# A change to a kernel

A Trainium2 kernel in raw Bass. Each change is traced through the code before it is run; then its result is given, and at the end why.

## The inputs

The reference program's inputs, by name, type and shape:

~~~text
L0_attn_hidden: float32 [4, 512, 256]
L0_attn_time_decay: float32 [256]
L0_attn_time_first: float32 [256]
L0_attn_time_mix_key: float32 [1, 1, 256]
L0_attn_time_mix_value: float32 [1, 1, 256]
L0_attn_time_mix_receptance: float32 [1, 1, 256]
L0_attn_Wk: float32 [256, 256]
L0_attn_Wv: float32 [256, 256]
L0_attn_Wr: float32 [256, 256]
L0_attn_Wo: float32 [256, 256]
L0_ffn_w_router: float32 [16, 256]
L0_ffn_w_gate: float32 [16, 256, 256]
L0_ffn_w_up: float32 [16, 256, 256]
L0_ffn_w_down: float32 [16, 256, 256]
~~~

## The kernel

This version passes the check below. Parts that the changes do not touch are left out, as marked.

~~~python
import concourse.bass as bass
from concourse import mybir
from contextlib import ExitStack
BATCH, SEQ, D = 4, 512, 256
E, TOPK = 16, 4
P = 128
C = D // P
TOK = BATCH * SEQ
T = TOK // P
TB = SEQ // P
ROWS = TOK * TOPK
OUTER = 4
NEED = ROWS // P // 2
PAIRS = NEED // OUTER
BLOCKS = -(-(E - 1) // 4)
NP = NEED + 2 * BLOCKS
NT = 2 * NP
HALF = PAIRS // C
LN_EPS = 1e-5
NEG_INF = -1e38
assert OUTER * PAIRS == NEED and PAIRS % 2 == 0 and HALF == 4 and C == 2 and BATCH == OUTER
def rwkv_times_moe(nc, x_in, vec_in, wkT_in, wvT_in, wrT_in, woT_in, wrouT_in, wg_in, wu_in, wd_in, out):
    f32, i32 = mybir.dt.float32, mybir.dt.int32
    f16 = mybir.dt.float16
    ALU = mybir.AluOpType
    ACT = mybir.ActivationFunctionType
    X = mybir.AxisListType.X
    xn_rows = nc.dram_tensor("xn_rows", [TOK, D], f32, kind="Internal").ap()
    y_rows = nc.dram_tensor("y_rows", [ROWS, D], f32, kind="Internal").ap()
# ... lines 30 to 35 left out
    with ctx:
        def sb(name, shape, dt=f32):
            return ctx.enter_context(nc.sbuf_tensor(name, shape, dt))
        def sem(name):
            return ctx.enter_context(nc.semaphore(name))
# ... lines 41 to 43 left out
        kT = sb("kT", [P, C, TOK])
        vT = sb("vT", [P, C, TOK])
        rT = sb("rT", [P, C, TOK])
        woT = sb("woT", [P, C, D])
        ident = sb("ident", [P, P])
        vec = sb("vec", [P, 5 * C])
# ... lines 50 to 60 left out
        XNT = C * BATCH * (SEQ + 1)
        MIXN = C * SEQ
        arena = sb("arena", [P, XNT + 5 * MIXN + 3 * C * D])
        at = [0]
        def carve(n):
            at[0] += n
            return arena[:, at[0] - n:at[0]]
        xnT = carve(XNT).rearrange("p (c b s) -> p c b s", c=C, b=BATCH)
        diff = [carve(MIXN).rearrange("p (c s) -> p c s", c=C) for _ in range(2)]
        mix = [carve(MIXN).rearrange("p (c s) -> p c s", c=C) for _ in range(3)]
        wT = [carve(C * D).rearrange("p (c n) -> p c n", c=C) for _ in range(3)]
# ... lines 72 to 81 left out
        ta = carve(SEQ)
        tb = carve(SEQ)
        wrou = sb("wrou", [P, C, E])
        lgT = [kT[0:E, c, (BATCH - 1) * SEQ:] for c in range(2)]
        x_sb = rT[:, :, :].rearrange("p c (t n) -> p (c t) n", n=D)
        EARLY, LATE = 18, 5
        wdn_flat = wbig[:, 2 * C * E * D:]
        scr_at, scr_end = [C * E * D - (EARLY + LATE) * D], [C * E * D - LATE * D]
        def scratch(*shape):
            n = 1
            for s in shape:
                n *= s
            v = wdn_flat[:, scr_at[0]:scr_at[0] + n]
            scr_at[0] += n
            assert scr_at[0] <= scr_end[0]
            if len(shape) == 1:
                return v
            names = "abc"[:len(shape)]
            return v.rearrange(f"p ({' '.join(names)}) -> p {' '.join(names)}", **dict(zip(names, shape)))
        stats = scratch(T, 6)
        mv = scratch(T, 2)
        veps, rstd, nbias = (scratch(T) for _ in range(3))
        mhalf = scratch(TB)
        rmax, rsum, rinv, cgt = (scratch(T) for _ in range(4))
        z, gt, eq, pre, keep = (scratch(T, E) for _ in range(5))
        pos = z
        totT, incl, excl, cmp = (scratch(E, T) for _ in range(4))
        ntile, tstart, ones16 = (scratch(E) for _ in range(3))
        m8 = scratch(T, 8)
        prod = scratch(T, TOPK * E)
        pos4 = scratch(T, TOPK)
        posi, ptilei, prowi = (scratch(T * TOPK).bitcast(i32) for _ in range(3))
        jrow = scratch(T)
        srow = scratch(TOPK)
        upper, ones = scratch(P), scratch(P)
        tdiag, tcol, ended = scratch(E)[0:E], scratch(1)[0:E], scratch(NT)[0:E]
        scr_at[0], scr_end[0] = C * E * D - LATE * D, C * E * D
        prob, sel, slot = (scratch(T, E) for _ in range(3))
        wsum, winv = (scratch(T) for _ in range(2))
        ptile, prow = (scratch(T, TOPK) for _ in range(2))
        val = scratch(2, T)
        iota_row = scratch(P)
        iota16 = scratch(P // 2).bitcast(f16)
        padv = scratch(1)
        padt = scratch(NT)
        endi, endp = scratch(TOPK)[0:1].bitcast(i32), scratch(2, TOPK - 1)[0:1].bitcast(i32)
        tend = scratch(E)
        dve_slots = lambda t: 2 + t % 2
        RING = 4
        ohA = sb("ohA", [P, RING, TOPK, NT], f16)
        ohB = sb("ohB", [P, RING, TOPK, P], f16)
        eqs = sb("eqs", [P, T, TOPK * E])
        late_prod = ohB[:, :, :, :].rearrange("p r s n -> p (r s n)").bitcast(f32).rearrange("p (t n) -> p t n", t=T)
        wsel = ohA[:, :, :, :].rearrange("p r s n -> p (r s n)").bitcast(f32)[:, 0:T * E].rearrange("p (t n) -> p t n", t=T)
        coef = ohA[:, :, :, :].rearrange("p r s n -> p (r s n)").bitcast(f32)[:, T * E:2 * T * E].rearrange("p (t n) -> p t n", t=T)
        signed, token, odd, high = (sb(name, [P, NT]) for name in ("signed", "token", "odd", "high"))
        y4 = wbig[:, 0:T * TOPK * D].rearrange("p (s t n) -> p t s n", t=T, s=TOPK)
        acc = wbig[:, T * TOPK * D:T * (TOPK + 1) * D].rearrange("p (t n) -> p t n", t=T)
        assert (TOPK - 1) * T * D <= (E - TOPK + 1) * 2 * C * D and T * TOPK * D <= 2 * C * E * D
        xre = [kT[:, n % C, (n // C) * SEQ:(n // C + 1) * SEQ].rearrange("p (t n) -> p t n", n=D) for n in range(T // 2)]
        ps = ctx.enter_context(nc.psum_tensor("ps", [P, 8, 512], f32))
        B_XT, B_G, B_HT, B_Y, B_R = 0, 1, 5, 6, 7
        XN_BANK = [(B_XT, B_Y), (B_HT, B_G + 3)]
        S_BANK = [B_G, B_G + 1, B_G + 2, B_G + 3, B_R, B_XT, B_HT, B_Y]
        FRONT, BACK = range(5), range(5, T // 2)
        logits = ps[:, B_R, 0:T * E].rearrange("p (t e) -> p t e", t=T)
        prefix = ps[:, B_Y, 0:T * E].rearrange("p (t e) -> p t e", t=T)
        totals = ps[:, B_Y, T * E:2 * T * E].rearrange("p (t e) -> p e t", t=T)
        table = [ps[:, B_HT, 0:NT], ps[:, B_XT, 0:NT]]
        x_in_s = [sem(f"x_in{b}") for b in range(BATCH)]
        small_in = sem("small_in")
        wgu_in, wdn_in = sem("wgu_in"), sem("wdn_in")
        xn_stored = sem("xn_stored")
        consts = sem("consts")
        N_CONSTS = 13
        var_ready, rstd_ready, nbias_ready = sem("var_ready"), sem("rstd_ready"), sem("nbias_ready")
        rmul_ready, rmix_ready = sem("rmul_ready"), sem("rmix_ready")
        vmul_ready, vmix_ready = sem("vmul_ready"), sem("vmix_ready")
# ... lines 160 to 163 left out
        diff_ready, mix_ready = sem("diff_ready"), sem("mix_ready")
        decay_ready = sem("decay_ready")
        proj_psum, proj_out = sem("proj_psum"), sem("proj_out")
        lgt_psum, lgt_ready = sem("lgt_psum"), sem("lgt_ready")
        logits_ready, z_ready, ez_ready = sem("logits_ready"), sem("z_ready"), sem("ez_ready")
        sel_ready, count_ready = sem("sel_ready"), sem("count_ready")
        digits_ready = sem("digits_ready")
        ohA_ready, ohB_ready, oh_used = sem("ohA_ready"), sem("ohB_ready"), sem("oh_used")
        slots_known, weights_ready = sem("slots_known"), sem("weights_ready")
# ... lines 173 to 191 left out
        def wait(eng, s, value):
            if not isinstance(value, int) or value > 0:
                eng.wait_ge(s, value)
# ... lines 195 to 204 left out
        def _(sp):
            for b in range(BATCH):
                sp.dma_start(x_sb[:, b * TB:(b + 1) * TB, :], x_v[:, b]).then_inc(x_in_s[b], 16)
            for dst, src in ((vec[:, :], vec_in), (wrou[:, :, :], wrouT_in.rearrange("(c p) n -> p c n", p=P)),
                             (wT[0], wkT_in.rearrange("(c p) n -> p c n", p=P)),
                             (wT[1], wvT_in.rearrange("(c p) n -> p c n", p=P)),
                             (wT[2], wrT_in.rearrange("(c p) n -> p c n", p=P)),
                             (woT[:, :, :], woT_in.rearrange("(c p) n -> p c n", p=P))):
                sp.dma_start(dst, src).then_inc(small_in, 16)
            for b in range(BATCH):
                sp.wait_ge(xn_ready[b], 1)
                sp.dma_start(xn_v[:, b], x_sb[:, b * TB:(b + 1) * TB, :]).then_inc(xn_stored, 16)
            for half, src in ((0, wg_in), (1, wu_in)):
                for c in range(C):
                    sp.dma_start(wgu[:, :, c, half * D:(half + 1) * D],
                                 src.rearrange("e (c p) n -> c p e n", p=P)[c]).then_inc(wgu_in, 16)
            wd_v = wd_in.rearrange("e (c p) n -> c p e n", p=P)
            early_e = C * E - EARLY - LATE
            sp.dma_start(wdn[:, 0, 0:early_e], wd_v[0][:, 0:early_e]).then_inc(wdn_in, 16)
            sp.wait_ge(experts_ready, 1)
            sp.dma_start(wdn[:, 0, early_e:], wd_v[0][:, early_e:]).then_inc(wdn_in, 16)
            sp.dma_start(wdn[:, 1, 0:E - LATE], wd_v[1][:, 0:E - LATE]).then_inc(wdn_in, 16)
            sp.wait_ge(index_ready, 1)
            sp.wait_ge(slots_known, 3)
            sp.wait_ge(weights_ready, 1)
            sp.dma_start(wdn[:, 1, E - LATE:], wd_v[1][:, E - LATE:]).then_inc(wdn_in, 16)
            def reload(b):
                sp.wait_ge(wkv_ready, C * (b + 1))
                for n in range(C * b, C * (b + 1)):
                    sp.dma_start(xre[n], out_order(x_in)[:, 2 * n:2 * n + 2, :]).then_inc(xre_in, 16)
            for b in range(BATCH - 1):
                reload(b)
            counts = [sp.value_load(slot_done[0:1, n:n + 1], min_val=1, max_val=32 * (NP // 2))
                      for n in range(2 * (TOPK - 1))]
            pairs = sp.value_load(used[0:1, 2:3], min_val=NEED, max_val=NP)
            scattered = sp.value_load(used[0:1, 3:4], min_val=16 * NEED, max_val=16 * NP)
            for s in range(TOPK - 1):
                if s == TOPK - 2:
                    reload(BATCH - 1)
                for par in range(2):
                    sp.wait_ge(y_out[par], counts[2 * s + par])
                sp.dma_start(y4[:, :, s, :], y_v[:, :, s, :]).then_inc(y_in[s], 16)
            sp.wait_ge(y_psum, pairs)
            for i in range(2):
                sp.wait_ge(y_out[i], scattered)
            for n in range(T // 2):
                sp.dma_start(y4[:, 2 * n:2 * n + 2, TOPK - 1, :], y_v[:, 2 * n:2 * n + 2, TOPK - 1, :]).then_inc(y_last_in[n], 16)
            for n in range(T // 2):
                sp.wait_ge(res_ready, n + 1)
                sp.dma_start(out_v[:, 2 * n:2 * n + 2, :], acc[:, 2 * n:2 * n + 2, :]).then_inc(out_stored, 16)
            sp.wait_ge(out_stored, 16 * (T // 2))
        @block.gpsimd
        def _(pool):
            done = [0]
            def link(ins):
                done[0] += 1
                ins.then_inc(pool_step, 1)
                pool.wait_ge(pool_step, done[0])
            link(pool.memset(ident[:, :], 0.0))
            pool.affine_select(out=ident[:, :], in_=ident[:, :], compare_op=ALU.not_equal, fill=1.0,
                               base=0, pattern=[[-1, P]], channel_multiplier=1).then_inc(consts, 1)
            pool.memset(mhalf, -0.5).then_inc(consts, 1)
            link(pool.memset(keep, 1.0))
            pool.memset(keep[:, :, 0:1], 0.0).then_inc(consts, 1)
            pool.memset(ones, 1.0).then_inc(consts, 1)
            pool.memset(ones16, 1.0).then_inc(consts, 1)
            link(pool.memset(upper, 1.0))
            pool.affine_select(out=upper, in_=upper, compare_op=ALU.is_gt, fill=0.0,
                               base=0, pattern=[[1, P]], channel_multiplier=-1).then_inc(consts, 1)
            for dst, pattern, base, chan in ((iota_row, [[1, P]], 0, 0), (iota16, [[1, P]], 0, 0), (jrow, [[P, T]], 0, 0),
                                             (srow, [[1, TOPK]], 1, 0), (padv, [[1, 1]], ROWS + 1, 1),
                                             (val[:, 0, :], [[P, T]], 1, 1), (val[:, 1, :], [[-P, T]], -1, -1)):
                pool.iota(dst, pattern, base=base, channel_multiplier=chan,
                          allow_small_or_imprecise_dtypes=True).then_inc(consts, 1)
            pool.wait_ge(consts, N_CONSTS)
            for b in range(BATCH):
                t = slice(b * TB, (b + 1) * TB)
# ... lines 282 to 293 left out
            def add_before(b, w):
                if w == 2:
                    pool.wait_ge(rmul_ready, b + 1)
                    pool.tensor_tensor(mix[2], mix[2], xnT[:, :, b, 0:SEQ], ALU.add).then_inc(rmix_ready, 1)
                else:
                    pool.wait_ge(vmul_ready, b)
                    pool.tensor_tensor(mix[1], mix[1], xnT[:, :, b, 0:SEQ], ALU.add).then_inc(vmix_ready, 1)
# ... lines 301 to 306 left out
            add_before(2, 1)
            pool.wait_ge(digits_ready, 1)
            for t in range(T):
                if t == 2:
                    add_before(2, 2)
                if t == 12:
                    add_before(3, 1)
                if t >= RING:
                    pool.wait_ge(oh_used, t - RING + 1)
                for s in range(dve_slots(t), TOPK):
                    ins = pool.tensor_scalar(ohB[:, t % RING, s], iota_row, prow[:, t, s:s + 1], None, ALU.is_equal)
                ins.then_inc(ohB_ready, 1)
            add_before(3, 2)
            LAG = 4
            pool.wait_ge(index_ready, 1)
            pool.wait_ge(xn_stored, 16 * BATCH)
            def wait_alone(s, value):
                wait(pool, s, value)
                if not isinstance(value, int):
                    pool.sem_inc(pool_turn, 1)
# ... lines 327 to 370 left out
            def add(n, a, b, ready):
                pool.tensor_tensor(acc[:, 2 * n:2 * n + 2, :], a, b, ALU.add).then_inc(ready, 1)
# ... lines 373 to 384 left out
                add(n, acc[:, 2 * n:2 * n + 2, :], xre[n], res_ready)
        @block.scalar
        def _(act):
            def normalise(b):
                act.wait_ge(nbias_ready, b + 1)
                for t in range(b * TB, (b + 1) * TB):
                    ins = nc.scalar.activation(x_sb[:, t, :], x_sb[:, t, :], ACT.Identity,
                                               bias=nbias[:, t:t + 1], scale=rstd[:, t:t + 1])
                ins.then_inc(xn_ready[b], 1)
            def evac_xnt(b):
                for c in range(C):
                    act.wait_ge(xnt_psum, C * b + c + 1)
                    nc.scalar.copy(xnT[:, c, b, 1:SEQ + 1], ps[:, XN_BANK[b % 2][c], :]).then_inc(xnt_ready, 1)
            def scale_diff(b, w):
                act.wait_ge(diff_ready, b + 1)
                if b == 0:
                    act.wait_ge(small_in, 16 * 6)
                wait(act, proj_psum, ((b - 1) * 3 + w + 1) * C)
                for c in range(C):
                    ins = nc.scalar.activation(mix[w][:, c, :], diff[b % 2][:, c, :], ACT.Copy,
                                               scale=vec[:, (2 + w) * C + c:(2 + w) * C + c + 1])
                ins.then_inc(rmul_ready if w == 2 else vmul_ready, 1)
            def evac_lgt(b):
                act.wait_ge(lgt_psum, b + 1)
                wait(act, logits_ready, b - 1)
                nc.scalar.copy(lgT[b % 2], ps[0:E, B_G + b, :]).then_inc(lgt_ready, 1)
            normalise(0)
            normalise(1)
            evac_xnt(0)
            evac_xnt(1)
            evac_lgt(0)
            evac_xnt(2)
            evac_lgt(1)
            evac_xnt(3)
            evac_lgt(2)
            evac_lgt(3)
            scale_diff(0, 2)
            nc.scalar.activation(decay[:, :], vec[:, 0:C], ACT.Exp).then_inc(decay_ready, 1)
            act.wait_ge(z_ready, 1)
            nc.scalar.activation(prob, z, ACT.Exp).then_inc(ez_ready, 1)
            for b in range(BATCH):
                for w in range(3):
# ... lines 427 to 488 left out
        def _(pe):
            def product(dst, lhsT, rhs):
                for c in range(C):
                    ins = nc.tensor.matmul(dst, lhsT(c), rhs(c), start=(c == 0), stop=(c == C - 1))
                return ins
            def transpose_xn(b):
                pe.wait_ge(xn_ready[b], 1)
                for c in range(C):
                    wait(pe, xnt_ready, C * (b - 2) + c + 1)
                    for t in range(TB):
                        ins = nc.tensor.transpose(ps[:, XN_BANK[b % 2][c], t * P:(t + 1) * P],
                                                  x_sb[:, b * TB + t, c * P:(c + 1) * P], ident[:, :])
                    ins.then_inc(xnt_psum, 1)
            def route(b):
                pe.wait_ge(xnt_ready, C * (b + 1))
                product(ps[0:E, B_G + b, :], lambda c: wrou[:, c, :],
                        lambda c: xnT[:, c, b, 1:SEQ + 1]).then_inc(lgt_psum, 1)
            def transpose_logits(b):
                pe.wait_ge(lgt_ready, b + 1)
                for t in range(TB):
                    ins = nc.tensor.transpose(logits[:, b * TB + t, :], lgT[b % 2][:, t * P:(t + 1) * P], ident[0:E, 0:E])
                ins.then_inc(logits_ready, 1)
            pe.wait_ge(consts, N_CONSTS)
            transpose_xn(0)
            pe.wait_ge(small_in, 16 * 6)
            for b in range(1, BATCH):
                transpose_xn(b)
                if b >= 2:
                    transpose_logits(b - 2)
                route(b - 1)
            route(BATCH - 1)
            transpose_logits(BATCH - 2)
            transpose_logits(BATCH - 1)
            def project(b, between=lambda n: None):
                for w in range(3):
                    if w == 0 or b == 0 and w == 1:
                        pe.wait_ge(mix_ready, b + 1 + (w if b == 0 else 1))
                    elif w == 1:
                        pe.wait_ge(vmix_ready, b)
                    else:
                        pe.wait_ge(rmix_ready, b + 1)
                    for c in range(C):
                        n = (b * 3 + w) * C + c
                        wait(pe, proj_out, n - 3)
                        product(ps[:, B_G + n % 4, :], lambda h: wT[w][:, h, c * P:(c + 1) * P],
                                lambda h: mix[w][:, h, :]).then_inc(proj_psum, 1)
                        between(w * C + c)
            def count_rows(n):
                if n == 3:
                    pe.wait_ge(sel_ready, 1)
                    selr = sel.rearrange("p t e -> p (t e)")
                    nc.tensor.matmul(ps[:, B_Y, 0:T * E], upper, selr, start=True, stop=True)
                    nc.tensor.matmul(ps[:, B_Y, T * E:2 * T * E], ones, selr, start=True, stop=True).then_inc(count_ready, 1)
            def count_ended():
                pe.wait_ge(ended_ready, 1)
                nc.tensor.matmul(ps[0:1, B_R, 0:NT], ones[0:E, 0:1], ended, start=True, stop=True).then_inc(ended_psum, 1)
            placed = [0]
            def place_rows(tiles):
                for t in range(placed[0], placed[0] + tiles):
                    pe.wait_ge(ohA_ready, t + 1)
                    pe.wait_ge(ohB_ready, t + 1)
                    for s in range(TOPK):
                        ins = nc.tensor.matmul(table[s // 2], ohB[:, t % RING, s], ohA[:, t % RING, s],
                                               start=(t == 0 and s % 2 == 0), stop=(t == T - 1 and s % 2 == 1))
                    ins.then_inc(oh_used, 1)
                placed[0] += tiles
            project(0, count_rows)
            project(1)
            count_ended()
            project(2, lambda n: place_rows((0, 2, 2, 2, 2, 2)[n]))
            project(3, lambda n: place_rows((3, 3, 0, 0, 0, 0)[n]))
            assert placed[0] == T
            def transpose_x(i, par):
                pe.wait_ge(xg_in[par], 16 * (i - par + 2))
                wait(pe, xt_ready, i)
                for j in range(2):
                    for c in range(C):
                        ins = nc.tensor.transpose(ps[:, B_XT, (j * C + c) * P:(j * C + c + 1) * P],
                                                  xg[:, par, j, c * P:(c + 1) * P], ident[:, :])
                ins.then_inc(xt_psum, 1)
# ... lines 569 to 586 left out
            def experts_of(i):
                return [pe.value_load(tile_expert[0:1, bass.ds(2 * i + j, 1)], min_val=0, max_val=E - 1) for j in range(2)]
# ... lines 589 to 620 left out
            last = experts_of(last3 + 2)
            transpose_h(last3 + 2, 1)
            down(last3 + 2, 1, last)
            pe.wait_ge(wkv_ready, C * BATCH)
            for n in range(T // 2):
                if S_BANK[n] == B_XT:
                    pe.wait_ge(xt_ready, last3 + 4)
# ... lines 628 to 637 left out
        def _(dve):
            V = nc.vector
            base, done = [0], [0]
            def link(ins):
                done[0] += 1
                ins.then_inc(dve_step, 1)
                dve.wait_ge(dve_step, base[0] + done[0])
            def inner(a, n=E):
                return a.unsqueeze(2).to_broadcast([a.shape[0], a.shape[1], n])
# ... lines 647 to 670 left out
            dve.wait_ge(zcol, 1)
            V.tensor_tensor(diff[0], xnT[:, :, 0, 1:SEQ + 1], xnT[:, :, 0, 0:SEQ], ALU.subtract).then_inc(diff_ready, 1)
            def mixes(b):
                dve.wait_ge(diff_ready, b + 1)
                if b == 0:
                    dve.wait_ge(small_in, 16 * 6)
                for w in range(2 if b == 0 else 1):
                    wait(dve, proj_psum, ((b - 1) * 3 + w + 1) * C)
                    for c in range(C):
                        m = vec[:, (2 + w) * C + c:(2 + w) * C + c + 1]
                        ins = V.scalar_tensor_tensor(out=mix[w][:, c, :], in0=diff[b % 2][:, c, :], scalar=m,
                                                     in1=xnT[:, c, b, 0:SEQ], op0=ALU.mult, op1=ALU.add)
                    ins.then_inc(mix_ready, 1)
            mixes(0)
            dve.wait_ge(logits_ready, BATCH)
            link(V.tensor_reduce(rmax, logits, X, ALU.max))
            V.tensor_tensor(z, logits, inner(rmax), ALU.subtract).then_inc(z_ready, 1)
            dve.wait_ge(ez_ready, 1)
            link(V.tensor_reduce(rsum, prob, X, ALU.add))
            link(V.reciprocal(rinv, rsum))
            link(V.tensor_tensor(prob, prob, inner(rinv), ALU.mult))
            for t in range(T):
                ins = V.max(m8[:, t, :], prob[:, t, :])
            link(ins)
            kth = m8[:, :, TOPK - 1]
            dve.wait_ge(consts, N_CONSTS)
            V.tensor_tensor(gt, prob, inner(kth), ALU.is_gt)
            link(V.tensor_tensor(eq, prob, inner(kth), ALU.is_equal))
            V.tensor_reduce(cgt, gt, X, ALU.add)
            flat = lambda a: a.rearrange("p a b -> p (a b)")
            link(V.tensor_tensor_scan(flat(pre), flat(keep), flat(eq), 0.0, ALU.mult, ALU.add))
            link(V.tensor_tensor(pre, pre, inner(cgt), ALU.add))
            link(V.scalar_tensor_tensor(out=eq, in0=pre, scalar=float(TOPK), in1=eq, op0=ALU.is_le, op1=ALU.mult))
            V.tensor_tensor(sel, gt, eq, ALU.add).then_inc(sel_ready, 1)
            dve.wait_ge(sel_ready, 1)
            link(V.tensor_tensor_scan(flat(slot), flat(keep), flat(sel), 0.0, ALU.mult, ALU.add))
            link(V.tensor_tensor(slot, slot, sel, ALU.mult))
            dve.wait_ge(decay_ready, 1)
            V.tensor_scalar(decay[:, :], decay[:, :], -1.0, None, ALU.mult)
            mixes(1)
            dve.wait_ge(count_ready, 1)
            link(V.tensor_copy(totT, totals))
            link(V.tensor_tensor_scan(flat(incl), flat(keep), flat(totT), 0.0, ALU.mult, ALU.add))
            V.tensor_tensor(excl, incl, totT, ALU.subtract)
            link(V.tensor_tensor(cmp, inner(incl[:, :, T - 1], T), jrow.unsqueeze(1).to_broadcast([P, E, T]), ALU.is_gt))
            link(V.tensor_reduce(ntile, cmp, X, ALU.add))
            link(V.tensor_tensor_scan(tend, ones16, ntile, 0.0, ALU.mult, ALU.add))
            link(V.tensor_tensor(tstart, tend, ntile, ALU.subtract))
            link(V.scalar_tensor_tensor(out=excl, in0=inner(tstart, T), scalar=float(P), in1=excl, op0=ALU.mult, op1=ALU.add))
            link(V.tensor_tensor(pos, prefix, excl.rearrange("p e t -> p t e"), ALU.add))
            eq4 = eqs.rearrange("p t (s e) -> p t s e", s=TOPK)
            pr4 = prod.rearrange("p t (s e) -> p t s e", s=TOPK)
            by_slot = lambda a: a.unsqueeze(2).to_broadcast([P, T, TOPK, E])
            link(V.tensor_tensor(eq4, by_slot(slot), srow.unsqueeze(1).unsqueeze(3).to_broadcast([P, T, TOPK, E]), ALU.is_equal))
            link(V.tensor_tensor(pr4, eq4, by_slot(pos), ALU.mult))
            link(V.tensor_reduce(pos4, pr4, X, ALU.add))
            link(V.tensor_copy(posi, flat(pos4)))
            V.tensor_scalar(ptilei, posi, 7, None, ALU.logical_shift_right)
            link(V.tensor_scalar(prowi, posi, P - 1, None, ALU.bitwise_and))
            V.tensor_copy(flat(ptile), ptilei)
            V.tensor_copy(flat(prow), prowi).then_inc(digits_ready, 1)
            def row_weights():
                link(V.tensor_tensor(wsel, prob, sel, ALU.mult))
                link(V.tensor_reduce(wsum, wsel, X, ALU.add))
                link(V.reciprocal(winv, wsum))
                link(V.tensor_tensor(coef, wsel, inner(winv), ALU.mult))
                late4 = late_prod.rearrange("p t (s e) -> p t s e", s=TOPK)
                link(V.tensor_tensor(late4, eq4, by_slot(coef), ALU.mult))
                V.tensor_reduce(coef4[:, :, :], late4, X, ALU.add).then_inc(weights_ready, 1)
            def ended_before():
                link(V.tensor_tensor(tdiag, tend[0:E, :], ident[0:E, 0:E], ALU.mult))
                link(V.tensor_reduce(tcol, tdiag, X, ALU.add))
                V.tensor_scalar(ended, iota_row[0:E, 0:NT], tcol, None, ALU.is_ge).then_inc(ended_ready, 1)
# ... lines 744 to 755 left out
            def expert_of_tiles():
                dve.wait_ge(ended_psum, 1)
                V.tensor_scalar(tile_expert[:, :], ps[0:1, B_R, 0:NT], float(E - 1), None, ALU.min).then_inc(experts_ready, 1)
            ended_before()
            mixes(2)
            dve.wait_ge(digits_ready, 1)
            for t in range(T):
                if t == T // 2 + 1:
                    expert_of_tiles()
                if t == T // 2:
                    mixes(3)
                if t >= RING:
                    dve.wait_ge(oh_used, t - RING + 1)
                for s in range(dve_slots(t)):
                    V.tensor_scalar(ohB[:, t % RING, s], iota16, prow[:, t, s:s + 1], None, ALU.is_equal)
                for s in range(TOPK):
                    ins = V.tensor_scalar(ohA[:, t % RING, s], iota16[:, 0:NT], ptile[:, t, s:s + 1], val[:, s % 2, t:t + 1],
                                          ALU.is_equal, ALU.mult)
                ins.then_inc(ohA_ready, 1)
            dve.wait_ge(oh_used, T)
            V.memset(tok_idx[:, NT:], 0)
            V.tensor_scalar(high[:, :], table[1], 0.0, float(2 * TOK), ALU.not_equal, ALU.mult)
# ... lines 778 to 780 left out
            link(V.scalar_tensor_tensor(out=token[:, :], in0=signed[:, :], scalar=-1.0, in1=signed[:, :], op0=ALU.mult, op1=ALU.max))
            link(V.scalar_tensor_tensor(out=dst_idx[:, :], in0=token[:, :], scalar=-1.0, in1=padt, op0=ALU.add, op1=ALU.add))
            V.tensor_scalar(tok_idx[:, 0:NT], dst_idx[:, :], TOK - 1, None, ALU.bitwise_and).then_inc(index_ready, 1)
            V.tensor_copy(token[:, :], dst_idx[:, :])
            link(V.tensor_scalar(odd[:, :], signed[:, :], 0.0, float(TOK), ALU.is_lt, ALU.mult))
            link(V.tensor_tensor(token[:, :], token[:, :], odd[:, :], ALU.add))
            V.tensor_tensor(dst_idx[:, :], token[:, :], high[:, :], ALU.add).then_inc(dst_ready, 1)
            slots_done()
            row_weights()
            dve.wait_ge(rmix_ready, BATCH)
            def evac_h(i, par):
                dve.wait_ge(ht_psum, i + 1)
                wait(dve, y_psum, i - 1)
                V.tensor_copy(hT[:, par].rearrange("p j c t -> p (j c t)"), ps[:, B_HT, :]).then_inc(ht_ready, 1)
            def hidden(i, par):
                dve.wait_ge(sg_ready, i + 1)
                wait(dve, ht_psum, i - 1)
                V.tensor_tensor(hid[:, par], sg[:, par], ps[:, B_G + 2 * par:B_G + 2 * par + 2, D:2 * D], ALU.mult).then_inc(h_ready, 1)
            def wkv(o, c, part):
# ... lines 800 to 805 left out
                H = SEQ // 2
# ... lines 807 to 840 left out
            PARTS = (((0,), (1, 2)), ((), (3,)), ((4,), (5, 6)), ((7,), (8, 9)))
# ... lines 842 to 896 left out
def kernel(**inputs):
# ... lines 898 to 912 left out
    args = [nc.dram_tensor(k, v.shape, mybir.dt.from_np(v.dtype), kind="ExternalInput").ap() for k, v in arrays.items()]
    out = nc.dram_tensor("out", arrays["x_in"].shape, mybir.dt.float32, kind="ExternalOutput").ap()
# ... lines 915 to 918 left out
~~~

## The check

Each version is built for the chip and then run in the instruction-level simulator with its race detector on. The run must end, and the outputs must be finite and agree with the reference within bounds. A version can fail by a data race, a semaphore race, a deadlock, NaN or inf, wrong values, a read of memory that it has not written, or a refusal by the build. The simulator fills memory that was never written with NaN and refuses most reads of bytes that still belong to an earlier tile.

## Change 1, to the kernel above

~~~diff
--- before.py
+++ after.py
@@ -82,9 +82,8 @@
         ta = carve(SEQ)
         tb = carve(SEQ)
         wrou = sb("wrou", [P, C, E])
-        lgT = [kT[0:E, c, (BATCH - 1) * SEQ:] for c in range(2)]
         x_sb = rT[:, :, :].rearrange("p c (t n) -> p (c t) n", n=D)
-        EARLY, LATE = 18, 5
+        EARLY, LATE = 16, 7
         wdn_flat = wbig[:, 2 * C * E * D:]
         scr_at, scr_end = [C * E * D - (EARLY + LATE) * D], [C * E * D - LATE * D]
         def scratch(*shape):
@@ -102,39 +101,38 @@
         mv = scratch(T, 2)
         veps, rstd, nbias = (scratch(T) for _ in range(3))
         mhalf = scratch(TB)
-        rmax, rsum, rinv, cgt = (scratch(T) for _ in range(4))
-        z, gt, eq, pre, keep = (scratch(T, E) for _ in range(5))
-        pos = z
-        totT, incl, excl, cmp = (scratch(E, T) for _ in range(4))
-        ntile, tstart, ones16 = (scratch(E) for _ in range(3))
-        m8 = scratch(T, 8)
-        prod = scratch(T, TOPK * E)
-        pos4 = scratch(T, TOPK)
-        posi, ptilei, prowi = (scratch(T * TOPK).bitcast(i32) for _ in range(3))
-        jrow = scratch(T)
-        srow = scratch(TOPK)
-        upper, ones = scratch(P), scratch(P)
+        cgt = scratch(T)
+        gt, eq, pre, pos = (scratch(T, E) for _ in range(4))
+        incl, sel_by_e = (scratch(E, T) for _ in range(2))
+        ntile, base_row, ones16 = (scratch(E) for _ in range(3))
+        ntilei = scratch(E).bitcast(i32)
+        m8, k8 = (scratch(T, 8) for _ in range(2))
+        posi, ptilei, prowi = (scratch(T, TOPK).bitcast(i32) for _ in range(3))
+        before, ones = scratch(P), scratch(P)
         tdiag, tcol, ended = scratch(E)[0:E], scratch(1)[0:E], scratch(NT)[0:E]
         scr_at[0], scr_end[0] = C * E * D - LATE * D, C * E * D
-        prob, sel, slot = (scratch(T, E) for _ in range(3))
-        wsum, winv = (scratch(T) for _ in range(2))
-        ptile, prow = (scratch(T, TOPK) for _ in range(2))
+        prob, sel, slot, keep, z = (scratch(T, E) for _ in range(5))
+        rsum, rinv, wsum, winv = (scratch(T) for _ in range(4))
+        ptile, prow = scratch(T * TOPK // 2).bitcast(f16), scratch(T, TOPK)
         val = scratch(2, T)
         iota_row = scratch(P)
         iota16 = scratch(P // 2).bitcast(f16)
+        srow = scratch(TOPK)
         padv = scratch(1)
         padt = scratch(NT)
         endi, endp = scratch(TOPK)[0:1].bitcast(i32), scratch(2, TOPK - 1)[0:1].bitcast(i32)
         tend = scratch(E)
         dve_slots = lambda t: 2 + t % 2
-        RING = 4
+        RING = 8
         ohA = sb("ohA", [P, RING, TOPK, NT], f16)
         ohB = sb("ohB", [P, RING, TOPK, P], f16)
-        eqs = sb("eqs", [P, T, TOPK * E])
-        late_prod = ohB[:, :, :, :].rearrange("p r s n -> p (r s n)").bitcast(f32).rearrange("p (t n) -> p t n", t=T)
+        assert RING * TOPK * P == 2 * 2 * T * TOPK * E
+        late_prod = ohB[:, :, :, :].rearrange("p r s n -> p (r s n)").bitcast(f32)[:, 0:T * TOPK * E].rearrange("p (t n) -> p t n", t=T)
+        eqs = ohB[:, :, :, :].rearrange("p r s n -> p (r s n)").bitcast(f32)[:, T * TOPK * E:].rearrange("p (t n) -> p t n", t=T)
         wsel = ohA[:, :, :, :].rearrange("p r s n -> p (r s n)").bitcast(f32)[:, 0:T * E].rearrange("p (t n) -> p t n", t=T)
         coef = ohA[:, :, :, :].rearrange("p r s n -> p (r s n)").bitcast(f32)[:, T * E:2 * T * E].rearrange("p (t n) -> p t n", t=T)
-        signed, token, odd, high = (sb(name, [P, NT]) for name in ("signed", "token", "odd", "high"))
+        after_ohA = ohA[:, :, :, :].rearrange("p r s n -> p (r s n)").bitcast(f32)[:, 2 * T * E:]
+        signed, token, odd, high = (after_ohA[:, n * NT:(n + 1) * NT] for n in range(4))
         y4 = wbig[:, 0:T * TOPK * D].rearrange("p (s t n) -> p t s n", t=T, s=TOPK)
         acc = wbig[:, T * TOPK * D:T * (TOPK + 1) * D].rearrange("p (t n) -> p t n", t=T)
         assert (TOPK - 1) * T * D <= (E - TOPK + 1) * 2 * C * D and T * TOPK * D <= 2 * C * E * D
@@ -146,14 +144,14 @@
         FRONT, BACK = range(5), range(5, T // 2)
         logits = ps[:, B_R, 0:T * E].rearrange("p (t e) -> p t e", t=T)
         prefix = ps[:, B_Y, 0:T * E].rearrange("p (t e) -> p t e", t=T)
-        totals = ps[:, B_Y, T * E:2 * T * E].rearrange("p (t e) -> p e t", t=T)
+        totals = ps[:, B_Y, T * E:(T + 1) * E]
         table = [ps[:, B_HT, 0:NT], ps[:, B_XT, 0:NT]]
         x_in_s = [sem(f"x_in{b}") for b in range(BATCH)]
-        small_in = sem("small_in")
+        route_in, proj_in, wo_in = sem("route_in"), sem("proj_in"), sem("wo_in")
         wgu_in, wdn_in = sem("wgu_in"), sem("wdn_in")
         xn_stored = sem("xn_stored")
         consts = sem("consts")
-        N_CONSTS = 13
+        N_CONSTS = 12
         var_ready, rstd_ready, nbias_ready = sem("var_ready"), sem("rstd_ready"), sem("nbias_ready")
         rmul_ready, rmix_ready = sem("rmul_ready"), sem("rmix_ready")
         vmul_ready, vmix_ready = sem("vmul_ready"), sem("vmix_ready")
@@ -164,9 +162,8 @@
         diff_ready, mix_ready = sem("diff_ready"), sem("mix_ready")
         decay_ready = sem("decay_ready")
         proj_psum, proj_out = sem("proj_psum"), sem("proj_out")
-        lgt_psum, lgt_ready = sem("lgt_psum"), sem("lgt_ready")
         logits_ready, z_ready, ez_ready = sem("logits_ready"), sem("z_ready"), sem("ez_ready")
-        sel_ready, count_ready = sem("sel_ready"), sem("count_ready")
+        sel_ready, incl_ready, count_ready = sem("sel_ready"), sem("incl_ready"), sem("count_ready")
         digits_ready = sem("digits_ready")
         ohA_ready, ohB_ready, oh_used = sem("ohA_ready"), sem("ohB_ready"), sem("oh_used")
         slots_known, weights_ready = sem("slots_known"), sem("weights_ready")
@@ -205,12 +202,7 @@
         def _(sp):
             for b in range(BATCH):
                 sp.dma_start(x_sb[:, b * TB:(b + 1) * TB, :], x_v[:, b]).then_inc(x_in_s[b], 16)
-            for dst, src in ((vec[:, :], vec_in), (wrou[:, :, :], wrouT_in.rearrange("(c p) n -> p c n", p=P)),
-                             (wT[0], wkT_in.rearrange("(c p) n -> p c n", p=P)),
-                             (wT[1], wvT_in.rearrange("(c p) n -> p c n", p=P)),
-                             (wT[2], wrT_in.rearrange("(c p) n -> p c n", p=P)),
-                             (woT[:, :, :], woT_in.rearrange("(c p) n -> p c n", p=P))):
-                sp.dma_start(dst, src).then_inc(small_in, 16)
+            sp.dma_start(woT[:, :, :], woT_in.rearrange("(c p) n -> p c n", p=P)).then_inc(wo_in, 16)
             for b in range(BATCH):
                 sp.wait_ge(xn_ready[b], 1)
                 sp.dma_start(xn_v[:, b], x_sb[:, b * TB:(b + 1) * TB, :]).then_inc(xn_stored, 16)
@@ -268,10 +260,10 @@
             pool.memset(keep[:, :, 0:1], 0.0).then_inc(consts, 1)
             pool.memset(ones, 1.0).then_inc(consts, 1)
             pool.memset(ones16, 1.0).then_inc(consts, 1)
-            link(pool.memset(upper, 1.0))
-            pool.affine_select(out=upper, in_=upper, compare_op=ALU.is_gt, fill=0.0,
-                               base=0, pattern=[[1, P]], channel_multiplier=-1).then_inc(consts, 1)
-            for dst, pattern, base, chan in ((iota_row, [[1, P]], 0, 0), (iota16, [[1, P]], 0, 0), (jrow, [[P, T]], 0, 0),
+            link(pool.memset(before, -1.0))
+            pool.affine_select(out=before, in_=before, compare_op=ALU.is_ge, fill=0.0,
+                               base=0, pattern=[[-1, P]], channel_multiplier=1).then_inc(consts, 1)
+            for dst, pattern, base, chan in ((iota_row, [[1, P]], 0, 0), (iota16, [[1, P]], 0, 0),
                                              (srow, [[1, TOPK]], 1, 0), (padv, [[1, 1]], ROWS + 1, 1),
                                              (val[:, 0, :], [[P, T]], 1, 1), (val[:, 1, :], [[-P, T]], -1, -1)):
                 pool.iota(dst, pattern, base=base, channel_multiplier=chan,
@@ -314,7 +306,8 @@
                 if t >= RING:
                     pool.wait_ge(oh_used, t - RING + 1)
                 for s in range(dve_slots(t), TOPK):
-                    ins = pool.tensor_scalar(ohB[:, t % RING, s], iota_row, prow[:, t, s:s + 1], None, ALU.is_equal)
+                    ins = pool.tensor_scalar(ohB[:, t % RING, s], iota_row, prow[:, t, s:s + 1], val[:, 1 - s % 2, t:t + 1],
+                                             ALU.is_equal, ALU.mult)
                 ins.then_inc(ohB_ready, 1)
             add_before(3, 2)
             LAG = 4
@@ -385,6 +378,10 @@
                 add(n, acc[:, 2 * n:2 * n + 2, :], xre[n], res_ready)
         @block.scalar
         def _(act):
+            for dst, src in ((vec[:, :], vec_in), (wrou[:, :, :], wrouT_in.rearrange("(c p) n -> p c n", p=P))):
+                act.dma_start(dst, src).then_inc(route_in, 16)
+            for w, src in enumerate((wkT_in, wvT_in, wrT_in)):
+                act.dma_start(wT[w], src.rearrange("(c p) n -> p c n", p=P)).then_inc(proj_in, 16)
             def normalise(b):
                 act.wait_ge(nbias_ready, b + 1)
                 for t in range(b * TB, (b + 1) * TB):
@@ -398,26 +395,16 @@
             def scale_diff(b, w):
                 act.wait_ge(diff_ready, b + 1)
                 if b == 0:
-                    act.wait_ge(small_in, 16 * 6)
+                    act.wait_ge(route_in, 16 * 2)
                 wait(act, proj_psum, ((b - 1) * 3 + w + 1) * C)
                 for c in range(C):
                     ins = nc.scalar.activation(mix[w][:, c, :], diff[b % 2][:, c, :], ACT.Copy,
                                                scale=vec[:, (2 + w) * C + c:(2 + w) * C + c + 1])
                 ins.then_inc(rmul_ready if w == 2 else vmul_ready, 1)
-            def evac_lgt(b):
-                act.wait_ge(lgt_psum, b + 1)
-                wait(act, logits_ready, b - 1)
-                nc.scalar.copy(lgT[b % 2], ps[0:E, B_G + b, :]).then_inc(lgt_ready, 1)
             normalise(0)
             normalise(1)
-            evac_xnt(0)
-            evac_xnt(1)
-            evac_lgt(0)
-            evac_xnt(2)
-            evac_lgt(1)
-            evac_xnt(3)
-            evac_lgt(2)
-            evac_lgt(3)
+            for b in range(BATCH):
+                evac_xnt(b)
             scale_diff(0, 2)
             nc.scalar.activation(decay[:, :], vec[:, 0:C], ACT.Exp).then_inc(decay_ready, 1)
             act.wait_ge(z_ready, 1)
@@ -501,24 +488,20 @@
                     ins.then_inc(xnt_psum, 1)
             def route(b):
                 pe.wait_ge(xnt_ready, C * (b + 1))
-                product(ps[0:E, B_G + b, :], lambda c: wrou[:, c, :],
-                        lambda c: xnT[:, c, b, 1:SEQ + 1]).then_inc(lgt_psum, 1)
-            def transpose_logits(b):
-                pe.wait_ge(lgt_ready, b + 1)
-                for t in range(TB):
-                    ins = nc.tensor.transpose(logits[:, b * TB + t, :], lgT[b % 2][:, t * P:(t + 1) * P], ident[0:E, 0:E])
+                for t in range(b * TB, (b + 1) * TB):
+                    at_t = 1 + (t - b * TB) * P
+                    ins = product(logits[:, t, :], lambda c: xnT[:, c, b, at_t:at_t + P], lambda c: wrou[:, c, :])
                 ins.then_inc(logits_ready, 1)
             pe.wait_ge(consts, N_CONSTS)
             transpose_xn(0)
-            pe.wait_ge(small_in, 16 * 6)
-            for b in range(1, BATCH):
+            transpose_xn(1)
+            pe.wait_ge(route_in, 16 * 2)
+            for b in range(2, BATCH):
+                route(b - 2)
                 transpose_xn(b)
-                if b >= 2:
-                    transpose_logits(b - 2)
-                route(b - 1)
+            route(BATCH - 2)
             route(BATCH - 1)
-            transpose_logits(BATCH - 2)
-            transpose_logits(BATCH - 1)
+            pe.wait_ge(proj_in, 16 * 3)
             def project(b, between=lambda n: None):
                 for w in range(3):
                     if w == 0 or b == 0 and w == 1:
@@ -534,11 +517,13 @@
                                 lambda h: mix[w][:, h, :]).then_inc(proj_psum, 1)
                         between(w * C + c)
             def count_rows(n):
-                if n == 3:
+                if n == 2:
+                    flat_sel = sel.rearrange("p t e -> p (t e)")
                     pe.wait_ge(sel_ready, 1)
-                    selr = sel.rearrange("p t e -> p (t e)")
-                    nc.tensor.matmul(ps[:, B_Y, 0:T * E], upper, selr, start=True, stop=True)
-                    nc.tensor.matmul(ps[:, B_Y, T * E:2 * T * E], ones, selr, start=True, stop=True).then_inc(count_ready, 1)
+                    nc.tensor.matmul(ps[:, B_Y, 0:T * E], before, flat_sel, start=True, stop=False)
+                    pe.wait_ge(incl_ready, 1)
+                    nc.tensor.matmul(ps[:, B_Y, 0:T * E], ones, incl.rearrange("p e t -> p t e"), start=False, stop=True)
+                    nc.tensor.matmul(totals, ones, incl[:, :, T - 1], start=True, stop=True).then_inc(count_ready, 1)
             def count_ended():
                 pe.wait_ge(ended_ready, 1)
                 nc.tensor.matmul(ps[0:1, B_R, 0:NT], ones[0:E, 0:1], ended, start=True, stop=True).then_inc(ended_psum, 1)
@@ -548,15 +533,15 @@
                     pe.wait_ge(ohA_ready, t + 1)
                     pe.wait_ge(ohB_ready, t + 1)
                     for s in range(TOPK):
-                        ins = nc.tensor.matmul(table[s // 2], ohB[:, t % RING, s], ohA[:, t % RING, s],
+                        ins = nc.tensor.matmul(table[1 - s // 2], ohB[:, t % RING, s], ohA[:, t % RING, s],
                                                start=(t == 0 and s % 2 == 0), stop=(t == T - 1 and s % 2 == 1))
                     ins.then_inc(oh_used, 1)
                 placed[0] += tiles
             project(0, count_rows)
-            project(1)
+            project(1, lambda n: place_rows((0, 0, 0, 1, 2, 2)[n]))
             count_ended()
-            project(2, lambda n: place_rows((0, 2, 2, 2, 2, 2)[n]))
-            project(3, lambda n: place_rows((3, 3, 0, 0, 0, 0)[n]))
+            project(2, lambda n: place_rows((2, 2, 2, 2, 3, 0)[n]))
+            project(3)
             assert placed[0] == T
             def transpose_x(i, par):
                 pe.wait_ge(xg_in[par], 16 * (i - par + 2))
@@ -621,6 +606,7 @@
             last = experts_of(last3 + 2)
             transpose_h(last3 + 2, 1)
             down(last3 + 2, 1, last)
+            pe.wait_ge(wo_in, 16)
             pe.wait_ge(wkv_ready, C * BATCH)
             for n in range(T // 2):
                 if S_BANK[n] == B_XT:
@@ -673,7 +659,7 @@
             def mixes(b):
                 dve.wait_ge(diff_ready, b + 1)
                 if b == 0:
-                    dve.wait_ge(small_in, 16 * 6)
+                    dve.wait_ge(route_in, 16 * 2)
                 for w in range(2 if b == 0 else 1):
                     wait(dve, proj_psum, ((b - 1) * 3 + w + 1) * C)
                     for c in range(C):
@@ -682,54 +668,54 @@
                                                      in1=xnT[:, c, b, 0:SEQ], op0=ALU.mult, op1=ALU.add)
                     ins.then_inc(mix_ready, 1)
             mixes(0)
+            flat = lambda a: a.rearrange("p a b -> p (a b)")
             dve.wait_ge(logits_ready, BATCH)
-            link(V.tensor_reduce(rmax, logits, X, ALU.max))
-            V.tensor_tensor(z, logits, inner(rmax), ALU.subtract).then_inc(z_ready, 1)
-            dve.wait_ge(ez_ready, 1)
-            link(V.tensor_reduce(rsum, prob, X, ALU.add))
-            link(V.reciprocal(rinv, rsum))
-            link(V.tensor_tensor(prob, prob, inner(rinv), ALU.mult))
             for t in range(T):
-                ins = V.max(m8[:, t, :], prob[:, t, :])
+                ins = V.max(m8[:, t, :], logits[:, t, :])
             link(ins)
             kth = m8[:, :, TOPK - 1]
             dve.wait_ge(consts, N_CONSTS)
-            V.tensor_tensor(gt, prob, inner(kth), ALU.is_gt)
-            link(V.tensor_tensor(eq, prob, inner(kth), ALU.is_equal))
+            V.tensor_tensor(gt, logits, inner(kth), ALU.is_gt)
+            link(V.tensor_tensor(eq, logits, inner(kth), ALU.is_equal))
             V.tensor_reduce(cgt, gt, X, ALU.add)
-            flat = lambda a: a.rearrange("p a b -> p (a b)")
             link(V.tensor_tensor_scan(flat(pre), flat(keep), flat(eq), 0.0, ALU.mult, ALU.add))
             link(V.tensor_tensor(pre, pre, inner(cgt), ALU.add))
             link(V.scalar_tensor_tensor(out=eq, in0=pre, scalar=float(TOPK), in1=eq, op0=ALU.is_le, op1=ALU.mult))
+            link(V.tensor_tensor(sel_by_e.rearrange("p e t -> p t e"), gt, eq, ALU.add))
             V.tensor_tensor(sel, gt, eq, ALU.add).then_inc(sel_ready, 1)
+            V.tensor_tensor_scan(flat(incl), flat(keep), flat(sel_by_e), 0.0, ALU.mult, ALU.add).then_inc(incl_ready, 1)
             dve.wait_ge(sel_ready, 1)
-            link(V.tensor_tensor_scan(flat(slot), flat(keep), flat(sel), 0.0, ALU.mult, ALU.add))
-            link(V.tensor_tensor(slot, slot, sel, ALU.mult))
+            V.tensor_tensor(z, logits, inner(m8[:, :, 0]), ALU.subtract).then_inc(z_ready, 1)
+            dve.wait_ge(count_ready, 1)
+            link(V.tensor_scalar(ntilei, totals, float(P - 1), None, ALU.add))
+            link(V.tensor_scalar(ntilei, ntilei, 7, None, ALU.logical_shift_right))
+            link(V.tensor_copy(ntile, ntilei))
+            link(V.tensor_tensor_scan(tend, ones16, ntile, 0.0, ALU.mult, ALU.add))
+            link(V.tensor_tensor(base_row, tend, ntile, ALU.subtract))
+            link(V.tensor_scalar(base_row, base_row, float(P), 1.0, ALU.mult, ALU.add))
+            link(V.tensor_tensor(pos, prefix, base_row.unsqueeze(1).to_broadcast([P, T, E]), ALU.add))
+            link(V.tensor_tensor(pos, pos, sel, ALU.mult))
+            for t in range(T):
+                ins = V.max(k8[:, t, :], pos[:, t, :])
+            link(ins)
+            link(V.tensor_scalar(posi, k8[:, :, 0:TOPK], -1.0, None, ALU.add))
+            V.tensor_scalar(ptilei, posi, 7, None, ALU.logical_shift_right)
+            link(V.tensor_scalar(prowi, posi, P - 1, None, ALU.bitwise_and))
+            V.tensor_copy(prow, prowi)
+            V.tensor_copy(ptile, flat(ptilei)).then_inc(digits_ready, 1)
             dve.wait_ge(decay_ready, 1)
             V.tensor_scalar(decay[:, :], decay[:, :], -1.0, None, ALU.mult)
             mixes(1)
-            dve.wait_ge(count_ready, 1)
-            link(V.tensor_copy(totT, totals))
-            link(V.tensor_tensor_scan(flat(incl), flat(keep), flat(totT), 0.0, ALU.mult, ALU.add))
-            V.tensor_tensor(excl, incl, totT, ALU.subtract)
-            link(V.tensor_tensor(cmp, inner(incl[:, :, T - 1], T), jrow.unsqueeze(1).to_broadcast([P, E, T]), ALU.is_gt))
-            link(V.tensor_reduce(ntile, cmp, X, ALU.add))
-            link(V.tensor_tensor_scan(tend, ones16, ntile, 0.0, ALU.mult, ALU.add))
-            link(V.tensor_tensor(tstart, tend, ntile, ALU.subtract))
-            link(V.scalar_tensor_tensor(out=excl, in0=inner(tstart, T), scalar=float(P), in1=excl, op0=ALU.mult, op1=ALU.add))
-            link(V.tensor_tensor(pos, prefix, excl.rearrange("p e t -> p t e"), ALU.add))
             eq4 = eqs.rearrange("p t (s e) -> p t s e", s=TOPK)
-            pr4 = prod.rearrange("p t (s e) -> p t s e", s=TOPK)
             by_slot = lambda a: a.unsqueeze(2).to_broadcast([P, T, TOPK, E])
-            link(V.tensor_tensor(eq4, by_slot(slot), srow.unsqueeze(1).unsqueeze(3).to_broadcast([P, T, TOPK, E]), ALU.is_equal))
-            link(V.tensor_tensor(pr4, eq4, by_slot(pos), ALU.mult))
-            link(V.tensor_reduce(pos4, pr4, X, ALU.add))
-            link(V.tensor_copy(posi, flat(pos4)))
-            V.tensor_scalar(ptilei, posi, 7, None, ALU.logical_shift_right)
-            link(V.tensor_scalar(prowi, posi, P - 1, None, ALU.bitwise_and))
-            V.tensor_copy(flat(ptile), ptilei)
-            V.tensor_copy(flat(prow), prowi).then_inc(digits_ready, 1)
             def row_weights():
+                dve.wait_ge(ez_ready, 1)
+                V.tensor_reduce(rsum, prob, X, ALU.add)
+                link(V.tensor_tensor_scan(flat(slot), flat(keep), flat(sel), 0.0, ALU.mult, ALU.add))
+                V.tensor_tensor(slot, slot, sel, ALU.mult)
+                link(V.reciprocal(rinv, rsum))
+                V.tensor_tensor(eq4, by_slot(slot), srow.unsqueeze(1).unsqueeze(3).to_broadcast([P, T, TOPK, E]), ALU.is_equal)
+                link(V.tensor_tensor(prob, prob, inner(rinv), ALU.mult))
                 link(V.tensor_tensor(wsel, prob, sel, ALU.mult))
                 link(V.tensor_reduce(wsum, wsel, X, ALU.add))
                 link(V.reciprocal(winv, wsum))
@@ -757,19 +743,22 @@
                 dve.wait_ge(ended_psum, 1)
                 V.tensor_scalar(tile_expert[:, :], ps[0:1, B_R, 0:NT], float(E - 1), None, ALU.min).then_inc(experts_ready, 1)
             ended_before()
-            mixes(2)
             dve.wait_ge(digits_ready, 1)
             for t in range(T):
                 if t == T // 2 + 1:
                     expert_of_tiles()
                 if t == T // 2:
-                    mixes(3)
-                if t >= RING:
-                    dve.wait_ge(oh_used, t - RING + 1)
+                    mixes(2)
+                if t % 2 == 0:
+                    r = t % RING
+                    if t >= RING:
+                        dve.wait_ge(oh_used, t + 2 - RING)
+                    V.tensor_tensor(ohA[:, r:r + 2].rearrange("p r s n -> p (r s) n"),
+                                    iota16[:, 0:NT].unsqueeze(1).to_broadcast([P, 2 * TOPK, NT]),
+                                    ptile[:, t * TOPK:(t + 2) * TOPK].unsqueeze(2).to_broadcast([P, 2 * TOPK, NT]),
+                                    ALU.is_equal)
                 for s in range(dve_slots(t)):
-                    V.tensor_scalar(ohB[:, t % RING, s], iota16, prow[:, t, s:s + 1], None, ALU.is_equal)
-                for s in range(TOPK):
-                    ins = V.tensor_scalar(ohA[:, t % RING, s], iota16[:, 0:NT], ptile[:, t, s:s + 1], val[:, s % 2, t:t + 1],
+                    ins = V.tensor_scalar(ohB[:, t % RING, s], iota16, prow[:, t, s:s + 1], val[:, 1 - s % 2, t:t + 1],
                                           ALU.is_equal, ALU.mult)
                 ins.then_inc(ohA_ready, 1)
             dve.wait_ge(oh_used, T)
@@ -787,6 +776,7 @@
             V.tensor_tensor(dst_idx[:, :], token[:, :], high[:, :], ALU.add).then_inc(dst_ready, 1)
             slots_done()
             row_weights()
+            mixes(3)
             dve.wait_ge(rmix_ready, BATCH)
             def evac_h(i, par):
                 dve.wait_ge(ht_psum, i + 1)
~~~

### Trace

1. Hunks in order.
- Layout: `lgT` dropped; `EARLY, LATE = 16, 7`; `keep`, `z`, `srow` move to the late scratch; new `before`, `k8`, `sel_by_e`, `ntilei`, `base_row`; `ptile` becomes f16.
- `RING = 8`; `eqs` and `signed`..`high` now lie over `ohB` and `ohA`.
- `totals` shrinks to 16 columns of bank 6.
- Semaphores: `small_in` splits into `route_in`, `proj_in`, `wo_in`; `incl_ready` is new; `lgt_*` go; `N_CONSTS = 12`.
- SP keeps the `woT` load; the Activation queue issues vec, wrou and wT.
- Pool: `before` replaces `upper`, and `ohB` carries `val`.
- ACT: `evac_lgt` removed.
- PE: `route` writes logits directly; `count_rows` runs at n == 2 with an accumulation; `table[1 - s // 2]`; tiles are placed as (0,0,0,1,2,2) in `project(1)` and (2,2,2,2,3,0) in `project(2)`; a `wo_in` wait is added.
- DVE: routing runs on logits, positions come from `V.max`, `mixes(2)` moves to t == 8, `mixes(3)` goes after `row_weights`, and `ohA` is built two tiles at a time.

2. Do the scratch regions fit? Early limit is 16*256 = 4096 words. stats 96, mv 32, three T 48, mhalf 4, cgt 16, four [T,E] 1024, two [E,T] 512, three E 48, ntilei 16, m8 and k8 256, three digit arrays 192, before and ones 256, tdiag/tcol/ended 97: 2597. Late limit is 1792: 1280 + 64 + 32 + 64 + 32 + 128 + 64 + 4 + 1 + 80 + 4 + 6 + 16 = 1775. Both asserts hold. SBUF growth is 2560 + 4096 for the rings, less 4096 for `eqs` and 1280 for four [P, NT] tensors: 1280 bytes per partition. The total cannot be formed from the printed lines.

3. Does `consts` reach 12? ident, mhalf, keep, ones, ones16, before make 6. The iota loop now has iota_row, iota16, srow, padv and two val rows, 6 more. The sum is 12.

4. Is every input loaded before use? `route_in` gets 2 * 16 and all readers wait for 32. `proj_in` gets 48, and PE waits for it before `project`. `wo_in` gets 16, waited before the output product. Each wait asks for the full total, which the Trainium skill's DMA page says is the point where all data has landed.

5. Are the logits right? `route` contracts xnT [128, 128 tokens] with wrou [128, 16] for c = 0, 1, with start on c = 0. Each pair finishes before the next start in bank 7, and the skill's PSUM page says that a start clears bits, not data. DVE reads bank 7 only after `logits_ready` is 4. This closes.

6. Is the prefix the exclusive count? `before[k, i]` is -1 where k - i >= 0, so the first product gives minus the selected rows k >= i of the tile. The second adds the sum over k of `incl`, the total through tile t. The result is the count of earlier rows. `totals` starts in the same bank only after the prefix group has finished. The rhs of the second product is a three-dimensional view with 256 elements against a flat 256-column output; no printed line refuses it, and this stays a small risk.

7. Does the reversed order agree? `k8` is descending, so index s is slot 3 - s. (3 - s) // 2 is `1 - s // 2`, and (3 - s) % 2 is `1 - s % 2`; table and sign match. `val` reaches 2048 in magnitude, exact in f16. The value moved from ohA to ohB leaves the product unchanged.

8. Does the ring protect its slots? At t = 8 DVE rewrites ohA slots 0 and 1 after `oh_used` >= 2; at t = 14, slots 6 and 7 after 8. For ohB at t = 9, slot 1 needs `oh_used` >= 2, which the even trip has already waited for. Pool waits t - 7. The slots are safe.

9. Can PE get its tiles in `project(1)`? By hand: `project(0)` leaves `proj_psum` at 6. In `project(1)`, n = 0, 1, 2, 3 bring it to 10, and `place_rows(1)` then wants tile 0. Pool must first pass `add_before(2, 1)`: `pool.wait_ge(vmul_ready, b)` with b = 2. The ACT side is `scale_diff(2, 1)`, waiting `((b - 1) * 3 + w + 1) * C` = (3 + 1 + 1) * 2 = 10. That is met, so this step does not block and tiles 0 and 1 can be built by Pool.

10. Next trip, n = 4 (w = 2, c = 0): its product brings `proj_psum` to 11, then `between(4)` calls `place_rows(2)` with `placed[0]` = 1, covering t = 1 and t = 2. For t = 2 PE executes `pe.wait_ge(ohB_ready, 3)`. What does Pool need for the third increment? Its loop reads `if t == 2: add_before(2, 2)` ahead of the tensor_scalar calls for t = 2. That call runs `pool.wait_ge(rmul_ready, b + 1)`, so 3. `ohB_ready` stands at 2.

11. Who raises `rmul_ready` to 3? `scale_diff(b, 2)` raises it once per batch, so three increments need a call with b >= 2. `scale_diff(2, 2)` first waits `proj_psum` >= ((2 - 1) * 3 + 2 + 1) * 2 = 12; b = 3 would ask for more. The twelfth increment is the product at n = 5 of `project(1)`, which PE issues after `place_rows(2)`. The ring is closed: PE waits for Pool's tile 2, Pool for ACT's `rmul_ready`, ACT for PE's twelfth product. The ACT calls are in left-out lines, but their order cannot help, since the wait sits inside the printed `scale_diff`.

12. Does the larger ring or another engine break this cycle? RING governs only `oh_used`, not reached at t = 2. DVE's share of ohB signals `ohA_ready`, not `ohB_ready`. In the older schedule the first tiles were placed in `project(2)` at n = 1, after `proj_psum` had passed 12, so the Pool wait at t == 2 was harmless there.

13. Remaining places: `mixes(2)` at t = 8 waits `proj_psum` 8, already met. `late_prod` and `eqs` are written after `oh_used` = T. `after_ohA` has 1280 - 512 = 768 words for 320. Placed tiles total 5 + 11 = 16.

14. Weighing: the cycle of steps 10 and 11 depends on counts, not timing, and is met on every schedule in `project(1)`, before any output. The matmul view in step 6 is only a slight build risk. The forecast is a hang, with PE on `ohB_ready` 3, Pool on `rmul_ready` 3 and ACT unable to pass `proj_psum` 12.

Verdict before the run: it deadlocks (chance of passing: 4 in 100).

### Result

The version deadlocked.

~~~text
DeadlockException: Deadlock detected!
simulate(): machine quiescent with 46 timeline(s) still parked — deadlock:
  core 0 I-1461: parked on SemWait { wait: SyncWait { sync_type: semaphore, id: 141, ant_name: Some("ohB_ready"), wait_mode: sem_ge_imm, wait_value: Some(3), wait_reg: None }, receive_overhead_ns: 29 }
  core 0 I-262: parked on SemWait { wait: SyncWait { sync_type: semaphore, id: 114, ant_name: Some("rmul_ready"), wait_mode: sem_ge_imm, wait_value: Some(3), wait_reg: None }, receive_overhead_ns: 35 }
[cut]
~~~

## Trying a fix

Steps 10 and 11 found this fault: the cut message parks I-1461 on `ohB_ready` 3, PE's, and I-262 on `rmul_ready` 3, Pool's. Pool's `add_before(2, 2)` must follow tile 4, the last that `project(1)` places; moving it keeps the new placement.

~~~diff
--- before.py
+++ after.py
@@ -300,5 +300,5 @@
             pool.wait_ge(digits_ready, 1)
             for t in range(T):
-                if t == 2:
+                if t == 5:
                     add_before(2, 2)
                 if t == 12:
~~~

Pool now builds tiles 0 to 4 without `rmul_ready` 3, so PE reaches its twelfth product. Tile 5 is wanted only after the thirteenth, and `rmix_ready` 3 only at n = 4 of `project(2)`. At n = 3, tile 12 needs `add_before(3, 1)`, whose `proj_psum` 16 is just met; the left-out ACT order remains a risk. The three-dimensional matmul view was built, but wrong values or races could still show. Chance of passing: 80 in 100.

The patched version failed with a data race.

~~~text
RaceCondition: Single-core race (core 0)
WRITE(arena) without proper synchronization with prior op READ(arena) which is DVE instruction #197, but this WRITE is only synchronized with DVE instructions through #195.
Prior Instruction I-5693 : DVE TensorScalarPtr wait:S[proj_psum]>=14 out=[dt.float32@arena_set+6152:[[10760, 128], [1, 512]]] in=[dt.float32@arena_set+5128:[[10760, 128], [1, 512]], dt.float32@vec_set+4:[[10, 128], [1, 1]], dt.float32@arena_set+1539:[[10760, 128], [1, 512]]] op0=AluOpType.mult reverse0=False op1=AluOpType.add reverse1=False apply_transpose=False is_tensor_scalar_addr=False is_scalar_tensor_tensor=True is_tensor_tensor_scan=False negate_second_output=False 
Current Instruction I-5697 : DVE Memset out=[dt.float32@arena_set+5633:[[10760, 128], [1, 1]]] mode=Const constant=0 
~~~

### A second try, on top of the first

The first fault is gone; a hidden race now shows. I-5693 is the c = 0 instruction of `mixes(3)`, DVE #197: `proj_psum` 14, reading `diff[1]` from column 5128. I-5697, a DVE memset of column 5633, lies in those 512 columns but is synchronized only through #195. Change 1 moved `mixes(3)` behind `row_weights`, so no later link covers it; `rmix_ready` 4 reaches back only to `proj_psum` 18. The lost order has a second part: `oh_used` 16 used to follow product 20, the last read of `mix[0]`; now it ends in `project(2)`. Left-out carves likely place later buffers there. Waiting for `mix_ready` 5 and `proj_psum` 20 before them supplies both and keeps `mixes(3)` in its new place.

~~~diff
--- before.py
+++ after.py
@@ -778,4 +778,6 @@
             row_weights()
             mixes(3)
+            dve.wait_ge(mix_ready, BATCH + 1)
+            dve.wait_ge(proj_psum, ((BATCH - 1) * 3 + 1) * C)
             dve.wait_ge(rmix_ready, BATCH)
             def evac_h(i, par):
~~~

`mix_ready` gets 2 + 1 + 1 + 1 = 5, the last from `mixes(3)`, so its reads are complete before the memset. `proj_psum` 20 needs only the first projection of batch 3, which needs that `mix_ready` and ACT's earlier evacuations, so no cycle is seen. Later left-out waits may have leaned on `oh_used` 16 for more than these reads, and wrong values could still show; these risks are moderate. Chance of passing: 80 in 100.

The patched version passed the check.

The run passes (not run on a chip), so the patch cures both faults, but with more order than needed. "must follow tile 4" is false: by the printed counts t == 3 suffices, though it was not run and ACT's order is left out. PE passes `proj_psum` 20 only after `mix_ready` 5, so the `mix_ready` wait adds nothing to the other. For the reported race `mix_ready` 5 is enough by the printed code. The 20 wait rests on guessed carves and also holds DVE behind products 19 and 20. Neither wait was run alone. `mixes(3)` before the links in `row_weights` is another place, and those links would cover only DVE's own reads.

## Why change 1 failed

For the deadlock, the deciding rule comes from the code: a wait must not sit before work that its own increment depends on. On a chip (not run) the same counts would hang.

The race has its own rule: the detector does not take program order between two compute instructions on DVE as proof that the earlier one's read has finished. There, a later write to the same bytes needs a wait that follows the reader's completion, or an explicit drain. Before the change `mixes(3)` stood at `t == T // 2`, and the `link` calls after the loop supplied that wait. The message is the detector's; no run here shows that a chip would give wrong values from this race.

The trace in hindsight. The forecast of a hang was right, and steps 10 and 11 decided it; ACT's wait follows from the printed `scale_diff`. Step 9 left the order of ACT's calls and `diff_ready` to left-out lines, but step 11 does not rest on them. The trace missed the second fault: step 1 lists the move of `mixes(3)` after `row_weights`, yet step 13 checks `mixes(2)` alone and does not ask which wait still covers the reads of `mixes(3)`. The open doubt of step 6, whether the build takes the three-dimensional `incl` operand, is settled: the version was built and simulated, and the patched version keeps that line and passes.

To carry over. When a change moves PE's consumption of tiles ahead of later matmuls, recount every wait inside the producer's loop before that tile, and follow it back through each engine to see whether it needs a matmul still behind the consuming wait. When it moves a read later, also check which wait still covers that read before its bytes are reused.
